# A change to a kernel

A Trainium2 kernel in raw Bass. Each change is traced through the code before it is run; then its result is given, and at the end why.

## The inputs

From the reference program:

~~~python
kernel_name = 'mk_prb_d1_jaxref_r8_713634'
_drawn_inputs = setup_inputs
def setup_inputs(seed: int=0):
    np.random.seed(seed)
    _w = jnp.asarray
    def _L0_attn_setup():
        import math
        import jax, jax.numpy as jnp
        import numpy as np
        D_MODEL = 128
        N_HEADS = 16
        HEAD_DIM = D_MODEL // N_HEADS
        def build_rope_cache(seq_len, head_dim):
            half = head_dim // 2
            inv_freq = 1.0 / 10000.0 ** (jnp.arange(half, dtype=jnp.float32) / half)
            pos = jnp.arange(seq_len, dtype=jnp.float32)
            angles = jnp.outer(pos, inv_freq)
            return (jnp.cos(angles)[None, None], jnp.sin(angles)[None, None])
        def apply_rope(x, cos, sin):
            half = x.shape[-1] // 2
            x1, x2 = (x[..., :half], x[..., half:])
            return jnp.concatenate((x1 * cos - x2 * sin, x1 * sin + x2 * cos), axis=-1)
        key = jax.random.key(seed)
        ks = jax.random.split(key, 5)
        B, S = (2, 256)
        bound = 1.0 / math.sqrt(D_MODEL)
        x = jax.random.normal(ks[0], (B, S, D_MODEL), dtype=jnp.float32)
        qkv_w = jax.random.uniform(ks[1], (3 * D_MODEL, D_MODEL), minval=-bound, maxval=bound, dtype=jnp.float32)
        qkv_b = jax.random.uniform(ks[2], (3 * D_MODEL,), minval=-bound, maxval=bound, dtype=jnp.float32)
        out_w = jax.random.uniform(ks[3], (D_MODEL, D_MODEL), minval=-bound, maxval=bound, dtype=jnp.float32)
        out_b = jax.random.uniform(ks[4], (D_MODEL,), minval=-bound, maxval=bound, dtype=jnp.float32)
        return {'x': x, 'qkv_w': qkv_w, 'qkv_b': qkv_b, 'out_w': out_w, 'out_b': out_b}
    _L0_attn_in = _L0_attn_setup()
    def _L0_ffn_setup():
        import jax, jax.numpy as jnp
        import numpy as np
        TOP_K = 2
        key = jax.random.key(seed)
        ks = jax.random.split(key, 6)
        B, S, D, F, E = (2, 256, 128, 512, 8)
        sd = 1.0 / np.sqrt(D)
        sf = 1.0 / np.sqrt(F)
        return {'x': jax.random.normal(ks[0], (B, S, D), jnp.float32), 'gate_w': jax.random.normal(ks[1], (D, E), jnp.float32) * sd, 'w1': jax.random.normal(ks[2], (E, D, F), jnp.float32) * sd, 'b1': jax.random.normal(ks[3], (E, F), jnp.float32) * 0.01, 'w2': jax.random.normal(ks[4], (E, F, D), jnp.float32) * sf, 'b2': jax.random.normal(ks[5], (E, D), jnp.float32) * 0.01}
    _L0_ffn_in = _L0_ffn_setup()
    _d = {'L0_attn_x': _L0_attn_in['x'], 'L0_attn_qkv_w': _L0_attn_in['qkv_w'], 'L0_attn_qkv_b': _L0_attn_in['qkv_b'], 'L0_attn_out_w': _L0_attn_in['out_w'], 'L0_attn_out_b': _L0_attn_in['out_b'], 'L0_ffn_gate_w': _L0_ffn_in['gate_w'], 'L0_ffn_w1': _L0_ffn_in['w1'], 'L0_ffn_b1': _L0_ffn_in['b1'], 'L0_ffn_w2': _L0_ffn_in['w2'], 'L0_ffn_b2': _L0_ffn_in['b2']}
    _x0 = _d['L0_attn_x']
    _d['L0_attn_x'] = jax.random.normal(jax.random.fold_in(jax.random.key(seed), 1), (8, 512, 128), dtype=_x0.dtype)
    del _x0
    return _d
def setup_inputs(seed=0):
    import zlib
    import numpy as np
    out = dict(_drawn_inputs(seed))
    spreads = {}
    factors = {'L0_ffn_b1': 8.0, 'L0_ffn_b2': 8.0}
    for name, (base, spread) in spreads.items():
        noise = np.random.default_rng([zlib.crc32(name.encode()), seed]).standard_normal(out[name].shape)
        drawn = base * np.exp(spread * noise) if base else spread * noise
        out[name] = jnp.asarray(drawn.astype(out[name].dtype))
    for name, factor in factors.items():
        out[name] = (out[name] * factor).astype(out[name].dtype)
    return out
~~~

## The kernel

This version passes the check below. Parts that the changes do not touch are left out, as marked.

~~~python
import math
from contextlib import ExitStack
import numpy as np
import concourse.bass as bass
from concourse import mybir
F32 = mybir.dt.float32
F32R = mybir.dt.float32r
U32, I32 = mybir.dt.uint32, mybir.dt.int32
BF16 = mybir.dt.bfloat16
ALU = mybir.AluOpType
ACT = mybir.ActivationFunctionType
AX = mybir.AxisListType
NB, S, D = 8, 512, 128
H, HD = 16, 8
HALF = HD // 2
P = 128
TJ = S // P
NT = NB * TJ
G = 4
NI = H // G
E, F = 8, 512
EPS = 1e-5
SCALE = 1.0 / math.sqrt(HD)
NEG = -1e38
SLOTS = 2
ST_BANKS = 3
N_AT = 5
PAIRS = 6
CHUNKS = [[(0, 0, 512)], [(0, 1, 384)], [(0, 2, 256), (256, 3, 128)]]
CHUNK_AT, CHUNK_W = [0, 512, 896], [512, 384, 384]
PW = sum(CHUNK_W)
BLOCKS = (2 * NB * S + E * (P - 1)) // P + 1
TURN = 8
ROOM = 4
BLOCKS += -BLOCKS % TURN
FC = F // P
EXPERTS_AT = 4
SCATTERS = 6
GATHERS = 2 * NT // (NB - EXPERTS_AT) // NI
CLEAR = 6
PIECES = 5 * 16
def rope_tables():
    inv = (1.0 / 10000.0 ** (np.arange(HALF, dtype=np.float32) / np.float32(HALF))).astype(np.float32)
    angle = np.outer(np.arange(S, dtype=np.float32), inv).astype(np.float32)
    cos, sin = np.cos(angle).T, np.sin(angle).T
    cos8 = np.concatenate([cos, cos], 0)
    sin8 = np.concatenate([-sin, sin], 0)
    return np.tile(np.stack([cos8, sin8], 1), (H, 1, 1)).astype(np.float32)
def routing_tables():
    return np.concatenate([np.tile(np.arange(E, 0, -1), (P, 1)), np.tile(np.arange(BLOCKS), (P, 1)),
                           np.ones((P, P)), np.triu(np.ones((P, P)), 1)], 1).astype(np.float32)
def pair_at(at):
    return divmod(PAIRS - 1 - at, 3)
class Batch:
    def __init__(self, n, turn=None):
        self.n, self.turn = n, turn
    def at(self, count, each):
        return count if self.turn is None else self.turn * int(2 * each) + count
    def plus(self, k):
        return Batch(self.n + k, self.turn)
def slots_of(n):
    more, most = n + 1 < NB, n + 2 < NB
    extras = [("", False), ("", False), ("", False), ("OP", n > 0)]
    out = []
    for i in range(NI):
        pairs = [[("S", i, p)] if more else [] for p in range(PAIRS)]
        if not more and i == 0:
            pairs[1] = [("S", i, 1)]
        name, there = extras[i]
        nv = ([("N", i)] if i > 0 or n > 0 else []) + (["V"] if i == 3 and more else [])
        for p in range(PAIRS):
            if p == N_AT:
                out += nv
            out += pairs[p]
            if p == 3 and there:
                out.append(name)
    return out
def ring_of(n):
    out = []
    for i in range(NI):
        for pair in range(PAIRS):
            out += [("T", i, pair, h) for h in range(2)]
            if pair in (3, 4) and i < 2 and n + 2 < NB:
                out.append(("QK"[i], pair - 3))
            if pair == 4 and i == 2 and n > 0:
                out.append("AT")
    return out
RING_PRO = [("QK"[k], h, b) for b in range(2) for k in range(2) for h in range(2)]
RING_START = [len(RING_PRO)]
for _n in range(NB):
    RING_START.append(RING_START[-1] + len(ring_of(_n)))
RING_FULL = len(ring_of(1))
def ring(key, b=None, where=None):
    if where == "pro":
        return RING_PRO.index(key)
    if where == "epi":
        return RING_START[NB]
    return b.at(RING_START[b.n] + ring_of(b.n).index(key), RING_FULL)
def _s(i):
    return [("S", i, p) for p in range(PAIRS)]
PRO = [("XT", 0), ("XT", 1), ("V", 0), ("XT", 2), ("XT", 3)] + _s(0)
PRO += [("XT", b) for b in range(4, NB)] + ["GT"] + _s(1) + ["GL"] + _s(2) + ["CT"] + _s(3)
EPI = ["N", "OP"]
START = [len(PRO)]
for _n in range(NB):
    START.append(START[-1] + len(slots_of(_n)))
FULL = len(slots_of(1))
assert all(len(slots_of(n)) == FULL for n in range(1, NB - 2))
def slot(key, b=None, where=None):
    if where == "pro":
        s = PRO.index(key)
    elif where == "epi":
        s = START[NB] + EPI.index(key)
    else:
        s = START[b.n] + slots_of(b.n).index(key)
        return s % SLOTS, b.at(s // SLOTS + 1, FULL / SLOTS)
    return s % SLOTS, s // SLOTS + 1
def block_kernel(nc, x, wqkv, qkb, vb, wo, ob, rope, gw, w1, w2, b2, route, out):
    ctx = ExitStack()
    with ctx:
        def sb(name, shape, dt=F32):
            return ctx.enter_context(nc.sbuf_tensor(name, shape, dt))
        def sem(name):
            return ctx.enter_context(nc.semaphore(name))
# ... lines 125 to 163 left out
        def parts(room, *shapes):
            views, at = [], 0
            for shape in shapes:
                n = math.prod(shape)
                v = room[:, at:at + n]
                views.append(v if len(shape) == 1 else v.rearrange("p (a b) -> p a b", a=shape[0]) if len(shape) == 2
                             else v.rearrange("p (a b c) -> p a b c", a=shape[0], b=shape[1]))
                at += n
            return views
# ... lines 173 to 176 left out
        YB = 4
# ... lines 178 to 189 left out
        st = ctx.enter_context(nc.psum_tensor("st", [P, ST_BANKS, 512], F32))
        wk = ctx.enter_context(nc.psum_tensor("wk", [P, SLOTS, 2, 512], F32))
        po = ctx.enter_context(nc.psum_tensor("po", [P, 512], F32))
        h_ps, y_ps, xT_ps = [st[:, k] for k in range(2)], [st[:, 2], po], [wk[:, k, 0] for k in range(2)]
        xg_dram = nc.dram_tensor("xg_dram", (BLOCKS * P, D), F32, kind="Internal").ap()
        y_dram = nc.dram_tensor("y_dram", (BLOCKS * P, D), F32, kind="Internal").ap()
# ... lines 196 to 218 left out
        results_added = sem("results_added")
# ... lines 220 to 269 left out
        m_dram = nc.dram_tensor("m_dram", (NI, 2, G * TJ, P), F32, kind="Internal").ap()
        N_CONST = 4 * 16
        def wait(eng, s, v):
            if not (isinstance(v, int) and v <= 0):
                eng.wait_ge(s, v)
        def loops(eng, step, experts):
            for n in range(NB):
                if n == EXPERTS_AT:
                    experts()
                step(Batch(n))
        class Block:
            def __init__(self, n, turn=None):
                self.n, self.turn, self.p, self.q = n, turn, n % 2, n % ROOM
            def plus(self, v):
                return self.times(1, v)
            def times(self, v, c=0):
                return self.n * v + c if self.turn is None else self.turn * (TURN * v) + (self.n * v + c)
            def landed(self, c=0):
                v = 16 * (self.n // ROOM + 1 + c)
                return v if self.turn is None else self.turn * (16 * (TURN // ROOM)) + v
            def later(self, v):
                return Block(self.n + v, self.turn)
        def blocks(eng, body, ahead):
            for n in range(TURN):
                body(Block(n), True)
            with eng.Fori(1, BLOCKS // TURN - 1) as turn:
                for n in range(TURN):
                    body(Block(n, turn), True)
            for n in range(BLOCKS - TURN, BLOCKS):
                body(Block(n), n + ahead < BLOCKS)
        def expert_of(eng, k):
            at = k.plus(0)
            return eng.value_load(expert[0:1, at:at + 1] if isinstance(at, int) else expert[0:1, bass.ds(at, 1)],
                                  min_val=0, max_val=E - 1)
        def experts_stored(eng):
            for q in range(ROOM):
                eng.wait_ge(y_stored[q], 16 * (BLOCKS // ROOM))
        block = ctx.enter_context(nc.Block())
        @block.sync
        def _(sp):
            for b in range(NB):
                if b == 2:
                    sp.wait_ge(weights_loaded, 32)
                sp.dma_start(acc[:, TJ * b:TJ * b + TJ, :], x_v[:, b]).then_inc(x_loaded[b], 16)
            def stack(b, i):
                p = b.n % 2
                if b.n >= 2:
                    sp.wait_ge(st_full, ring(("T", i, PAIRS - 1, 1), b.plus(-2)) + 1)
                wait(sp, split, b.at(2 * b.n + 2, 2))
                wait(sp, stacked[i], b.at(PIECES * b.n, PIECES))
                src = slice(32 * i, 32 * i + 32)
                both = stacks[p][:, :, i, :]
                for dst, what in ((both[0:P:4, 0], halves[src, 2]), (both[0:P:4, 1], halves[src, 1]),
                                  (both[1:P:4], halves[src, 2:4]), (both[2:P:4], halves[src, 0:2]),
                                  (both[3:P:4, 0], zeros[:, :])):
                    sp.dma_start(dst.bitcast(F32), what.bitcast(F32)).then_inc(stacked[i], 16)
            def put_mrows(b, i):
                wait(sp, mrow_done, b.at(NI * b.n + i + 1, NI))
                sp.dma_start(m_dram[i].rearrange("r (g j) t -> (g j) r t", g=G),
                             mrow[i][:, :, :].bitcast(F32)).then_inc(mstored, 16)
                sp.wait_ge(mstored, b.at(16 * (NI * b.n + i + 1), 16 * NI))
                wait(sp, mrows[i], b.at(32 * b.n, 32))
                sp.wait_ge(stacked[i], b.at(PIECES * (b.n + 1), PIECES))
                for r in range(2):
                    sp.dma_start(stack_q[b.n % 2][3 + 4 * r:P:32, i, :].bitcast(F32),
                                 m_dram[i, r].rearrange("(g j) t -> g (j t)", g=G)).then_inc(mrows[i], 16)
            sp.wait_ge(zeros_set, 1)
            sp.wait_ge(ones_set, 2)
            for i in range(NI):
                stack(Batch(0), i)
            sp.wait_ge(blank_set, 1)
            for k in range(0, BLOCKS, CLEAR):
                sp.dma_start(xg_dram[k * P:(k + CLEAR) * P, :].rearrange("(k p) d -> p k d", p=P),
                             blank[:, :, :]).then_inc(slots_cleared, 16)
            put_mrows(Batch(0), 0)
            for i in range(NI):
                stack(Batch(1), i)
            for i in range(1, NI - 1):
                put_mrows(Batch(0), i)
            def load(k):
                wait(sp, block_turned, k.plus(1 - ROOM))
                at = k.times(P)
                src = xg_dram[at:at + P, :] if isinstance(at, int) else xg_dram[bass.ds(at, P), :]
                sp.dma_start(xg[k.q][:, :], src).then_inc(block_loaded[k.q], 16)
            def postponed(b, i):
                return b.n == EXPERTS_AT - 1 and i == NI - 1
            def step(b):
                for i in range(NI):
                    if b.n == EXPERTS_AT - 1 and i == NI - 2:
                        sp.wait_ge(tokens_scattered, 16 * 2 * NT)
                        for n in range(ROOM):
                            load(Block(n))
                    if i == 0:
                        put_mrows(b, NI - 1)
                    elif b.n + 1 < NB and not postponed(b, i):
                        put_mrows(b.plus(1), i - 1)
                    if b.n + 2 < NB and not postponed(b, i):
                        stack(b.plus(2), i)
            def experts():
                blocks(sp, step_x, ROOM)
                store(Block(BLOCKS - 2))
                store(Block(BLOCKS - 1))
                put_mrows(Batch(EXPERTS_AT), NI - 2)
                stack(Batch(EXPERTS_AT + 1), NI - 1)
            def store(k):
                sp.wait_ge(y_ready, k.plus(1))
                at = k.times(P)
                dst = y_dram[at:at + P, :] if isinstance(at, int) else y_dram[bass.ds(at, P), :]
                sp.dma_start(dst, y[k.q][:, :]).then_inc(y_stored[k.q], 16)
            def step_x(k, more):
                if more:
                    load(k.later(ROOM))
                if k.turn is not None or k.n >= 2:
                    store(k.later(-2))
            loops(sp, step, experts)
            sp.wait_ge(results_added, 2 * NT)
            sp.wait_ge(acc_done, NB - 1)
            last = TJ * (NB - 1)
            sp.dma_start(out_v[:, 0:last, :], acc[:, 0:last, :]).then_inc(out_stored, 16)
            sp.wait_ge(acc_done, NB)
            sp.dma_start(out_v[:, last:, :], acc[:, last:, :]).then_inc(out_stored, 16)
            sp.wait_ge(out_stored, 32)
        @block.gpsimd
        def _(pool):
            nc.gpsimd.memset(ident[:, :], 0.0).then_inc(pool_consts_set, 1)
            nc.gpsimd.memset(half[:, :], -0.5).then_inc(pool_consts_set, 1)
            pool.wait_ge(pool_consts_set, 2)
            nc.gpsimd.affine_select(out=ident[:, :], in_=ident[:, :], pattern=[[-1, P]], compare_op=ALU.not_equal,
                                    fill=1.0, base=0, channel_multiplier=1).then_inc(ident_ready, 1)
            def root(b):
                pool.wait_ge(variance_ready, b + 1)
                nc.gpsimd.tensor_tensor(rstd[:, TJ * b:TJ * b + TJ], rstd[:, TJ * b:TJ * b + TJ], half[:, :],
                                        ALU.pow).then_inc(rstd_ready, 1)
            root(0)
# ... lines 404 to 417 left out
            def rope_qk(b, k):
                key = ("QK"[k], 1)
                pool.wait_ge(st_free, (ring(key, b.plus(-2)) if b.n > 1 else ring((*key, b.n), None, "pro")) + 1)
                wait(pool, split, b.at(2 * b.n, 2))
                a_, b_ = ev[:, 2 * k], ev[:, 2 * k + 1]
                nc.gpsimd.tensor_tensor(a_, a_, rope_sb[:, 0], ALU.mult).then_inc(rope_products, 1)
                nc.gpsimd.tensor_tensor(b_, b_, rope_sb[:, 1], ALU.mult).then_inc(rope_products, 1)
                pool.wait_ge(rope_products, b.at(4 * b.n + 2 * k + 2, 4))
                nc.gpsimd.tensor_tensor(qk[:, k], a_, b_, ALU.add).then_inc(roped, 1)
# ... lines 427 to 429 left out
            root(7)
            rope_qk(Batch(1), 0)
            rope_qk(Batch(1), 1)
            pool.wait_ge(consts_loaded, N_CONST)
            for b in range(NB):
# ... lines 435 to 438 left out
            def link(ins):
                links[0] += 1
                ins.then_inc(rank_step, 1)
                pool.wait_ge(rank_step, links[0])
            pool.wait_ge(counts_ready, 2)
            a, step, upto = 0, 1, sums[2]
            while step < NT:
                nc.gpsimd.tensor_copy(sums[a][:, 0:step, :], upto[:, 0:step, :])
                link(nc.gpsimd.tensor_tensor(sums[a][:, step:, :], upto[:, step:, :], upto[:, :NT - step, :], ALU.add))
                upto, a, step = sums[a], 1 - a, 2 * step
            rank = sums[a]
            link(nc.gpsimd.tensor_tensor(rank[:, :, :], upto[:, :, :], sums[2][:, :, :], ALU.subtract))
            link(nc.gpsimd.tensor_tensor(rank[:, :, :], rank[:, :, :], sums[3][:, :, :], ALU.add))
            pool.wait_ge(starts_ready, 1)
            link(nc.gpsimd.tensor_tensor(rank[:, :, :], rank[:, :, :], starts[:, :].unsqueeze(1).to_broadcast([P, NT, E]), ALU.add))
            for c in range(2):
                link(nc.gpsimd.tensor_tensor(picked[:, c], rank[:, :, :], chosen[:, c], ALU.mult))
# ... lines 456 to 461 left out
            def scatter(n):
                t, c = divmod(n, 2)
                nc.gpsimd.indirect_dma_start(xg_dram[:, :], bass.IndirectOffsetOnAxis(place[:, c, t:t + 1], 0),
                                             xn[:, t, :], None).then_inc(tokens_scattered, 16)
            def gather(n):
                t, c = divmod(n, 2)
                wait(pool, results_added, n - YB + 1)
                nc.gpsimd.indirect_dma_start(yg[:, n % YB, :], None, y_dram[:, :],
                                             bass.IndirectOffsetOnAxis(place[:, c, t:t + 1], 0)).then_inc(results_gathered[n % YB], 16)
            def step(b):
                for i in range(NI):
                    gpar = i % 2
                    period = NI * b.n + i
                    for u in range(PAIRS):
                        c, gp = u % 3, u // 3
                        pool.wait_ge(st_free, ring(("T", i, u, 1), b) + 1)
                        at = CHUNK_AT[c]
                        if c < 2:
                            v = probs[gpar][:, 2 * gp:2 * gp + 2, at:at + P]
                            pat = [[0, 2], [1, P]]
                            nc.gpsimd.affine_select(out=v, in_=v, pattern=pat, compare_op=ALU.is_ge, fill=0.0,
                                                    base=0, channel_multiplier=-1).then_inc(masked, 1)
                        else:
                            for k in range(2):
                                v = probs[gpar][:, 2 * gp:2 * gp + 2, at + 256 * k:at + 256 * k + P]
                                last = nc.gpsimd.affine_select(out=v, in_=v, pattern=[[0, 2], [1, P]],
                                                               compare_op=ALU.is_ge, fill=0.0, base=0,
                                                               channel_multiplier=-1)
                                last.then_inc(masked, 1)
                    if i < 2 and b.n + 2 < NB:
                        rope_qk(b.plus(2), i)
                    if b.n < EXPERTS_AT:
                        if period == 0:
                            pool.wait_ge(places_ready, 1)
                            pool.wait_ge(slots_cleared, 16 * (BLOCKS // CLEAR))
                        for n in range(SCATTERS * period, min(SCATTERS * (period + 1), 2 * NT)):
                            scatter(n)
                    else:
                        for n in range(GATHERS):
                            gather(GATHERS * (period - NI * EXPERTS_AT) + n)
            loops(pool, step, lambda: experts_stored(pool))
        @block.scalar
        def _(act):
            def evac_qk(b, k, where=None, halves=range(2)):
                wait(act, roped, b.at(2 * (b.n - 1) + k + 1, 2))
                if b.n == EXPERTS_AT + 2:
                    experts_stored(act)
                for h in halves:
                    n = ring(("QK"[k], h, b.n), None, where) if where else ring(("QK"[k], h), b.plus(-2))
                    m = 2 * k + h
                    act.wait_ge(st_full, n + 1)
                    nc.scalar.activation(ev[:, m], st[:, n % ST_BANKS, :], ACT.Identity, bias=qkb_sb[:, m:m + 1]).then_inc(st_free, 1)
            def evac_plain(key, b, where, dst, done, count):
                w, n = slot(key, b, where)
                act.wait_ge(wk_full[w], n)
                nc.scalar.activation(dst, wk[:, w, 0, :], ACT.Copy).then_inc(done, 1)
                act.wait_ge(done, count)
                act.sem_inc(wk_free[w], 1)
            nc.scalar.dma_start(w_sb[:, :], wqkv).then_inc(weights_loaded, 16)
            nc.scalar.dma_start(qkb_sb[:, :], qkb).then_inc(weights_loaded, 16)
            nc.scalar.dma_start(rope_sb[:, :, :], rope).then_inc(rope_loaded, 16)
            nc.scalar.dma_start(vb_sb[:, :], vb.partition_broadcast(P)).then_inc(consts_loaded, 16)
            nc.scalar.dma_start(gw_sb[:, :], gw).then_inc(consts_loaded, 16)
            nc.scalar.dma_start(ob_sb[:, :], ob.partition_broadcast(P)).then_inc(consts_loaded, 16)
            nc.scalar.dma_start(wo_sb[:, :], wo).then_inc(consts_loaded, 16)
            nc.scalar.dma_start(table[:, :], route).then_inc(routing_loaded, 16)
            for b in range(2):
                evac_plain(("XT", b), None, "pro", xnT[:, S * b:S * b + S], xnT_ready, b + 1)
            act.wait_ge(weights_loaded, 32)
            for b in range(2):
                evac_qk(Batch(b), 0, "pro")
                evac_qk(Batch(b), 1, "pro")
            for b in range(2, NB):
                evac_plain(("XT", b), None, "pro", xnT[:, S * b:S * b + S], xnT_ready, b + 1)
            def evac_o(b, i):
                act.wait_ge(pv_done, b.at(NI * b.n + i + 1, NI))
                if NI * b.n + i >= 2:
                    of, at = divmod(NI * b.n + i - 1, NI)
                    w, n = slot(("N", at), Batch(of))
                    act.wait_ge(wk_full[w], n)
                nc.scalar.activation(o_sb[i % 2][:, :], po[:, :], ACT.Copy).then_inc(o_evac, 1)
            def evac_at(b, key_b, where):
                if b.n > 0:
                    w, n = slot("OP", b)
                    act.wait_ge(wk_full[w], n)
                n = ring("AT", key_b, where)
                act.wait_ge(st_full, n + 1)
                nc.scalar.activation(attnT[:, :], st[:, n % ST_BANKS, :], ACT.Copy).then_inc(st_free, 1)
            def exps(b, i, pair):
                gp, c = divmod(pair, 3)
                group = NI * b.n + i
                if pair == 0:
                    wait(act, pv_done, b.at(group - 1, NI))
                if pair == 0 and group == 1:
                    act.wait_ge(shares_ready, 1)
# ... lines 557 to 559 left out
                for h in range(2):
                    n = ring(("T", i, pair, h), b)
                    act.wait_ge(st_full, n + 1)
                    nc.scalar.activation(probs[i % 2][:, 2 * gp + h, at:at + w], st[:, n % ST_BANKS, 0:w],
                                         ACT.Exp, scale=SCALE).then_inc(st_free, 1)
            def step(b):
                most = b.n + 2 < NB
                for i in range(NI):
                    if b.n == EXPERTS_AT - 1 and i == 2:
                        act.wait_ge(tokens_scattered, 16 * 2 * NT)
                        nc.scalar.dma_start(w1_sb[:, :, :], w1).then_inc(w1_loaded, 16)
                    exps(b, i, 0)
                    exps(b, i, 1)
                    exps(b, i, 2)
                    if i > 0 or b.n > 0:
                        evac_o(b if i else b.plus(-1), (i - 1) % NI)
                    if b.n == EXPERTS_AT - 1 and i == 3:
                        nc.scalar.dma_start(w2_sb[:, :, 0:F], w2).then_inc(w2_loaded, 16)
                        nc.scalar.dma_start(w2_sb[:, :, F:], b2.partition_broadcast(P)).then_inc(w2_loaded, 16)
                    exps(b, i, 3)
                    if i < 2 and most:
                        evac_qk(b.plus(2), i, halves=(0,))
                    exps(b, i, 4)
                    if i < 2 and most:
                        evac_qk(b.plus(2), i, halves=(1,))
                    if i == 2 and b.n > 0:
                        evac_at(b.plus(-1), b, None)
                    exps(b, i, 5)
            def turn(k):
                act.wait_ge(block_turned, k.plus(1))
                wait(act, up_done, k.plus(-1))
                nc.scalar.activation(xgT[k.p][:, :], xT_ps[k.p][:, 0:P], ACT.Copy).then_inc(xgT_ready, 1)
            def gelu(k):
                act.wait_ge(up_done, k.plus(1))
                act.wait_ge(w1_copied, k.plus(1))
                wait(act, down_done, k.plus(-1))
                for c in range(FC):
                    last = nc.scalar.activation(h[k.p][:, c, :], h_ps[k.p][:, c * P:c * P + P], ACT.Gelu,
                                                bias=w1_e[k.p][:, F + c:F + c + 1])
                last.then_inc(gelu_done, 1)
            def step_x(k, more):
                if more:
                    turn(k.later(2))
                if k.turn is not None or k.n + 1 < BLOCKS:
                    gelu(k.later(1))
            def experts():
                act.wait_ge(split, 2 * (EXPERTS_AT + 2))
                turn(Block(0))
                turn(Block(1))
                gelu(Block(0))
                blocks(act, step_x, 2)
                act.wait_ge(y_ready, BLOCKS)
# ... lines 612 to 622 left out
        def _(dve):
# ... lines 624 to 628 left out
            def measure(b):
                dve.wait_ge(x_loaded[b], 16)
                for t in range(TJ * b, TJ * b + TJ):
                    nc.vector.bn_stats(stats[:, t, :], acc[:, t, :]).then_inc(bn_stats_done, 1)
                dve.wait_ge(bn_stats_done, TJ * (b + 1))
                for t in range(TJ * b, TJ * b + TJ):
                    nc.vector.bn_aggr(mv[:, t, :], stats[:, t, :]).then_inc(moments_ready, 1)
                dve.wait_ge(moments_ready, TJ * (b + 1))
                nc.vector.tensor_scalar_add(rstd[:, TJ * b:TJ * b + TJ], mv[:, TJ * b:TJ * b + TJ, 1],
                                            EPS).then_inc(variance_ready, 1)
            def normalise(b):
                dve.wait_ge(rstd_ready, b + 1)
                for t in range(TJ * b, TJ * b + TJ):
                    nc.vector.tensor_scalar(xn[:, t, :], acc[:, t, :], mv[:, t, 0:1], rstd[:, t:t + 1],
                                            ALU.subtract, ALU.mult).then_inc(xn_ready, 1)
            def rope_qk(b, k):
                key = ("QK"[k], 1)
                dve.wait_ge(st_free, (ring(key, b.plus(-2)) if b.n > 1 else ring((*key, b.n), None, "pro")) + 1)
                wait(dve, split, b.at(2 * b.n, 2))
                a_, b_ = ev[:, 2 * k], ev[:, 2 * k + 1]
                nc.vector.tensor_tensor(a_, a_, rope_sb[:, 0], ALU.mult).then_inc(rope_products, 1)
                nc.vector.tensor_tensor(b_, b_, rope_sb[:, 1], ALU.mult).then_inc(rope_products, 1)
                dve.wait_ge(rope_products, b.at(4 * b.n + 2 * k + 2, 4))
                nc.vector.tensor_tensor(qk[:, k], a_, b_, ALU.add).then_inc(roped, 1)
            def split_qk(b, k):
                dve.wait_ge(roped, b.at(2 * b.n + k + 1, 2))
                for p in range(NI):
                    wait(dve, stacked[p], b.at(PIECES * b.n, PIECES))
                nc.vector.tensor_copy(high[k], qk[:, k]).then_inc(high_ready, 1)
                dve.wait_ge(high_ready, b.at(2 * b.n + k + 1, 2))
                nc.vector.tensor_tensor(low[k], qk[:, k], high[k].bitcast(F32), ALU.subtract).then_inc(split, 1)
            def put_v(b, key, key_b, where):
                bank, n = slot(key, key_b, where)
                dve.wait_ge(wk_full[bank], n)
                wait(dve, pv_done, b.at(NI * (b.n - 1), NI))
                src = wk[:, bank, 0, :].rearrange("p (j h d) -> p j h d", j=TJ, h=H)
                bias = vb_sb[:, :].rearrange("p (h d) -> p h d", h=H).unsqueeze(1).to_broadcast([P, TJ, H, HD])
                nc.vector.tensor_tensor(v32[b.n % 2][:, :, :, 0:HD], src, bias, ALU.add).then_inc(v_ready, 1)
                dve.wait_ge(v_ready, b.at(b.n + 1, 1))
                dve.sem_inc(wk_free[bank], 1)
            def maxima(b, key_b, i, at, where=None, turns=False):
                gp, c = pair_at(at)
                if at == 0:
                    wait(dve, maxima_turned, b.at(NI * b.n + i - 1, NI))
                w, n = slot(("S", i, at), key_b, where)
                dve.wait_ge(wk_full[w], n)
                g = slice(2 * gp, 2 * gp + 2)
# ... lines 676 to 679 left out
                if turns:
                    nc.vector.tensor_reduce(dst, src, AX.X, ALU.max, negate=True).then_inc(first_reduced, 1)
                else:
                    nc.vector.tensor_reduce(dst, src, AX.X, ALU.max, negate=True).then_inc(wk_free[w], 1)
                if at == PAIRS - 1:
                    dve.wait_ge(wk_free[w], n)
                    nc.vector.tensor_copy(nm[i % 2][:, :, 0], part[i % 2][:, :, 0]).then_inc(nm_done, 1)
                    nc.vector.tensor_tensor(nm[i % 2][:, :, 1], part[i % 2][:, :, 1], part[i % 2][:, :, 2],
                                            ALU.min).then_inc(nm_done, 1)
            def max_rows(b, key, key_b, i, where):
                w, n = slot(key, key_b, where)
                dve.wait_ge(wk_full[w], n)
                wait(dve, mrows[i], b.at(32 * b.n, 32))
                src = wk[0:G * TJ, w, 0, 3 * P:4 * P]
                nc.vector.tensor_copy(mrow[i][:, 0, :], src).then_inc(mrow_high_ready, 1)
                dve.wait_ge(mrow_high_ready, b.at(NI * b.n + i + 1, NI))
                nc.vector.tensor_tensor(mrow[i][:, 1, :], src, mrow[i][:, 0, :].bitcast(F32),
                                        ALU.subtract).then_inc(mrow_done, 1)
                dve.wait_ge(mrow_done, b.at(NI * b.n + i + 1, NI))
                dve.sem_inc(wk_free[w], 1)
            def norm(b, key, key_b, i, where=None):
                bank, n = slot(key, key_b, where)
                dve.wait_ge(wk_full[bank], n)
                src = wk[:, bank, 0, :].rearrange("p (j g c) -> p j g c", j=TJ, g=G)
                nc.vector.reciprocal(rec[:, :, :], src[:, :, :, HD]).then_inc(reciprocals_ready, 1)
                dve.wait_ge(reciprocals_ready, b.at(NI * b.n + i + 1, NI))
                if i == 0:
                    if b.n > 1:
                        dve.wait_ge(st_full, ring("AT", b.plus(-1)) + 1)
                dst = attn[b.n % 2][:, :, 32 * i:32 * i + 32].rearrange("p j (g d) -> p j g d", g=G)
                nc.vector.tensor_tensor(dst, src[:, :, :, 0:HD], rec[:, :, :].unsqueeze(3).to_broadcast([P, TJ, G, HD]),
                                        ALU.mult).then_inc(attn_done, 1)
                dve.wait_ge(attn_done, b.at(NI * b.n + i + 1, NI))
                dve.sem_inc(wk_free[bank], 1)
            def add_out(b, key_b, where=None):
                bank, n = slot("OP", key_b, where)
                dve.wait_ge(wk_full[bank], n)
                wait(dve, results_added, GATHERS * (NI * (b.n + 1 - EXPERTS_AT) + 2) if key_b else 2 * NT)
                row = b.at(TJ * b.n, TJ)
                t = acc[:, row:row + TJ, :] if isinstance(row, int) else acc[:, bass.ds(row, TJ), :]
                nc.vector.tensor_tensor(t, wk[:, bank, 0, :].rearrange("p (j d) -> p j d", j=TJ), t,
                                        ALU.add).then_inc(acc_done, 1)
                dve.wait_ge(acc_done, b.at(b.n + 1, 1))
                dve.sem_inc(wk_free[bank], 1)
            b0, b1 = Batch(0), Batch(1)
            measure(0)
            measure(1)
            normalise(0)
            measure(2)
            normalise(1)
            measure(3)
            normalise(2)
            measure(4)
            normalise(3)
            dve.wait_ge(rope_loaded, 16)
            rope_qk(b0, 0)
            split_qk(b0, 0)
            rope_qk(b0, 1)
            split_qk(b0, 1)
            dve.wait_ge(consts_loaded, N_CONST)
            put_v(b0, ("V", 0), None, "pro")
            measure(5)
            normalise(4)
            measure(6)
            normalise(5)
            measure(7)
            normalise(6)
            normalise(7)
            def first_maxima(i, places=range(PAIRS)):
                for pair in places:
                    turns = pair == 1 and i > 0
                    maxima(b0, None, i, pair, "pro", turns)
                    if turns:
                        dve.wait_ge(first_reduced, i)
                        max_rows(b0, ("S", i, 1), None, i - 1, "pro")
# ... lines 755 to 760 left out
            for half in range(2):
                nc.vector.tensor_copy(logits[:, half * NT // 2:(half + 1) * NT // 2, :].rearrange("p (b j) e -> p b j e", j=TJ),
                                      wk[:, bank, half, :].rearrange("p (j b x) -> p b j x", j=TJ, b=4)[:, :, :, 0:E]).then_inc(logits_ready, 1)
            dve.wait_ge(logits_ready, 2)
# ... lines 765 to 767 left out
            def link(ins):
                links[0] += 1
                ins.then_inc(routing_step, 1)
                dve.wait_ge(routing_step, links[0])
            def along_e(v):
                return v.unsqueeze(2).to_broadcast([P, NT, E])
            prefers = prefer.unsqueeze(1).to_broadcast([P, NT, E])
            dve.wait_ge(routing_loaded, 16)
            scores = logits
            def choose(c, scores):
                link(nc.vector.tensor_reduce(best[:, c], scores[:, :, :], AX.X, ALU.max))
                link(nc.vector.tensor_tensor(tmp[:, :, :], scores[:, :, :], along_e(best[:, c]), ALU.is_equal))
                link(nc.vector.tensor_tensor(tmp[:, :, :], tmp[:, :, :], prefers, ALU.mult))
                link(nc.vector.tensor_reduce(share[:, c], tmp[:, :, :], AX.X, ALU.max))
                link(nc.vector.tensor_tensor(chosen[:, c], prefers, along_e(share[:, c]), ALU.is_equal))
            choose(0, logits)
# ... lines 784 to 800 left out
            link(nc.vector.tensor_copy(starts[:, :], ends[0][:, :]))
            b, step = 0, 1
            while step < E:
                nc.vector.tensor_copy(ends[1 - b][:, 0:step], ends[b][:, 0:step])
                link(nc.vector.tensor_tensor(ends[1 - b][:, step:], ends[b][:, step:], ends[b][:, :E - step], ALU.add))
                b, step = 1 - b, 2 * step
            link(nc.vector.tensor_tensor(starts[:, :], ends[b][:, :], starts[:, :], ALU.subtract))
            nc.vector.tensor_scalar(starts[:, :], starts[:, :], float(P), None, ALU.mult).then_inc(starts_ready, 1)
# ... lines 809 to 818 left out
            def copy_w1(k, e):
                wait(dve, gelu_done, k.plus(-1))
                nc.vector.tensor_copy(w1_e[k.p][:, :], w1_sb[:, bass.ds(e, 1), :].squeeze(1)).then_inc(w1_copied, 1)
            def copy_w2(k, e):
                wait(dve, y_ready, k.plus(-1))
                nc.vector.tensor_copy(w2_e[k.p][:, :], w2_sb[:, bass.ds(e, 1), :].squeeze(1)).then_inc(w2_copied, 1)
            def finish(k):
                dve.wait_ge(down_done, k.plus(1))
                wait(dve, y_stored[k.q], k.landed(-1))
                nc.vector.tensor_tensor(y[k.q][:, :], y_ps[k.p][:, 0:D], w2_e[k.p][:, F:], ALU.add).then_inc(y_ready, 1)
            def step_x(k, more):
                if more:
                    e = expert_of(dve, k.later(2))
                    copy_w1(k.later(2), e)
                finish(k)
                if more:
                    copy_w2(k.later(2), e)
            def experts():
                dve.wait_ge(split, 2 * (EXPERTS_AT + 2))
                dve.wait_ge(w1_loaded, 16)
                first = [(k, expert_of(dve, k)) for k in (Block(0), Block(1))]
                for k, e in first:
                    copy_w1(k, e)
                dve.wait_ge(w2_loaded, 2 * 16)
                for k, e in first:
                    copy_w2(k, e)
                blocks(dve, step_x, 2)
            def add_expert(n):
                t, c = divmod(n, 2)
                dve.wait_ge(results_gathered[n % YB], 16 * (n // YB + 1))
                wait(dve, results_added, n)
                nc.vector.scalar_tensor_tensor(acc[:, t, :], yg[:, n % YB, :], share[:, c, t:t + 1], acc[:, t, :],
                                               ALU.mult, ALU.add).then_inc(results_added, 1)
            def step(b):
                more, most = b.n + 1 < NB, b.n + 2 < NB
                for i in range(NI):
                    for pair in range(PAIRS):
                        if pair == N_AT and (i > 0 or b.n > 0):
                            norm(b if i else b.plus(-1), ("N", i), b, (i - 1) % NI)
                        if pair == N_AT and i == 3 and more:
                            put_v(b.plus(1), "V", b, None)
                        if more:
                            maxima(b.plus(1), b, i, pair, None, pair == 1)
                        if pair == 1 and more:
                            dve.wait_ge(first_reduced, b.at(NI * b.n + i + NI, NI))
                        if pair == 1 and (more or i == 0):
                            max_rows(b if i == 0 else b.plus(1), ("S", i, 1), b, (i - 1) % NI, None)
                        if pair == 2 and i in (1, 2) and most:
                            split_qk(b.plus(2), i - 1)
                        if pair == 3 and i == 3 and b.n > 0:
                            add_out(b.plus(-1), b)
                    period = NI * (b.n - EXPERTS_AT) + i - 1
                    if period >= 0:
                        for n in range(GATHERS * period, GATHERS * (period + 1)):
                            add_expert(n)
            loops(dve, step, experts)
            for n in range(2 * NT - GATHERS, 2 * NT):
                add_expert(n)
            norm(Batch(NB - 1), "N", None, NI - 1, "epi")
            add_out(Batch(NB - 1), None, "epi")
        @block.tensor
        def _(pe):
            def fill(key, b, where=None):
                bank, n = slot(key, b, where)
                wait(pe, wk_free[bank], n - 1)
                return bank
            def scores(b, key_b, i, at, where=None, turns=None, beside=None):
                if beside is not None:
                    n = ring(("T", i, at, 0), beside)
                    if at == 0:
                        pe.wait_ge(mrows[i], beside.at(32 * (beside.n + 1), 32))
                    pe.wait_ge(st_free, n + 2 - ST_BANKS)
                if key_b is not None or where is not None:
                    w = fill(("S", i, at), key_b, where)
                if turns is not None:
                    of, ti = turns
                    pe.wait_ge(nm_done, of.at(2 * (NI * of.n + ti + 1), 2 * NI))
                    last = nc.tensor.matmul(wk[0:G * TJ, w, 0, 3 * P:4 * P], nm[ti % 2][:, :, :].rearrange("p g j -> p (g j)"),
                                            ident[:, :], start=True, stop=True, skip_group_check=True)
                    last.then_inc(maxima_turned, 1)
                    if b.n >= NB:
                        pe.wait_ge(maxima_turned, of.at(NI * of.n + ti + 1, NI))
                        pe.sem_inc(wk_full[w], 1)
                gp, c = pair_at(at)
                by_q = ([(P, 1), (0, 0)] if c == 0 else [(0, c + 1)]) if b.n < NB and (key_b or where) else []
                by_k = CHUNKS[at % 3][::-1] if beside is not None else []
                for piece in range(2):
                    if piece < len(by_k):
# ... lines 907 to 931 left out
            def weigh(b, i, tiles):
                pe.wait_ge(masked, b.at(8 * (NI * b.n + i) + (5 if tiles[-1] == 0 else 6 if tiles[-1] == 1 else 8), 8 * NI))
                if 0 in tiles:
                    if i == 0:
                        pe.wait_ge(v_ready, b.at(b.n + 1, 1))
                    wait(pe, o_evac, b.at(NI * b.n + i, NI))
                for c in range(3):
                    for at, kt, w in CHUNKS[c]:
# ... lines 940 to 945 left out
                if TJ - 1 in tiles:
                    last.then_inc(pv_done, 1)
            def turn_o(b, key, key_b, i, where=None):
                pe.wait_ge(o_evac, b.at(NI * b.n + i + 1, NI))
                bank = fill(key, key_b, where)
                for j in range(TJ):
                    last = nc.tensor.transpose(wk[:, bank, 0, j * P:j * P + P], o_sb[i % 2][:, j * P:j * P + P], ident[:, :])
                last.then_inc(wk_full[bank], 1)
            def project(b, k, where=None, halves=range(2)):
                pe.wait_ge(xnT_ready, b.n + 1)
                for h in halves:
                    m = 2 * k + h
                    n = ring(("QK"[k], h, b.n), None, where) if where else ring(("QK"[k], h), b.plus(-2))
                    wait(pe, st_free, n + 1 - ST_BANKS)
                    nc.tensor.matmul(st[:, n % ST_BANKS, :], w_sb[:, m * D:m * D + D], xnT[:, S * b.n:S * b.n + S],
                                     start=True, stop=True).then_inc(st_full, 1)
            def project_v(b, key, key_b, where=None):
                pe.wait_ge(xnT_ready, b.n + 1)
                bank = fill(key, key_b, where)
                for j in range(TJ):
                    last = nc.tensor.matmul(wk[:, bank, 0, j * D:j * D + D], xnT[:, S * b.n + j * P:S * b.n + j * P + P],
                                            w_sb[:, 4 * D:5 * D], start=True, stop=True)
                last.then_inc(wk_full[bank], 1)
            def turn_attn(b, key_b, where=None):
                pe.wait_ge(attn_done, b.at(NI * (b.n + 1), NI))
                n = ring("AT", key_b, where)
                pe.wait_ge(st_free, n + 1 - ST_BANKS)
                for j in range(TJ):
                    last = nc.tensor.transpose(st[:, n % ST_BANKS, j * P:j * P + P], attn[b.n % 2][:, j, :], ident[:, :])
                last.then_inc(st_full, 1)
            def project_out(b, key_b, where=None):
                pe.wait_ge(st_free, ring("AT", key_b.plus(0) if key_b else None, where) + 1)
                bank = fill("OP", key_b, where)
                for j in range(TJ):
                    last = nc.tensor.matmul(wk[:, bank, 0, j * D:j * D + D], attnT[:, j * P:j * P + P], wo_sb[:, :],
                                            start=True, stop=True)
                last.then_inc(wk_full[bank], 1)
            def turn_x(b):
                pe.wait_ge(xn_ready, TJ * (b + 1))
                bank = fill(("XT", b), None, "pro")
                for j in range(TJ):
                    last = nc.tensor.transpose(wk[:, bank, 0, j * P:j * P + P], xn[:, TJ * b + j, :], ident[:, :])
                last.then_inc(wk_full[bank], 1)
# ... lines 989 to 997 left out
            def wait_stack(b, i):
                pe.wait_ge(stacked[i], b.at(PIECES * (b.n + 1), PIECES))
            def first_scores(i):
                wait_stack(Batch(0), i)
                for pair in range(PAIRS):
                    scores(Batch(0), None, i, pair, "pro", (Batch(0), i - 1) if pair == 1 and i > 0 else None)
# ... lines 1004 to 1029 left out
            nc.tensor.matmul(wk[:, bank, 0, 0:NT * E], ones, flat, start=True, stop=True)
            nc.tensor.matmul(wk[:, bank, 0, NT * E:2 * NT * E], above, flat, start=True, stop=True).then_inc(wk_full[bank], 1)
            first_scores(3)
            def step(b):
                more, most = b.n + 1 < NB, b.n + 2 < NB
                b1, b2 = b.plus(1), b.plus(2)
                for i in range(NI):
                    prev, weighs = (b if i else b.plus(-1)), i > 0 or b.n > 0
                    if more:
                        wait_stack(b1, i)
                    for pair in range(PAIRS):
                        if pair == N_AT and weighs:
                            turn_o(prev, ("N", i), b, (i - 1) % NI)
                        if pair == N_AT and i == 3 and more:
                            project_v(b1, "V", b)
                        turned = (b if i == 0 else b1, (i - 1) % NI) if pair == 1 and (more or i == 0) else None
                        scores(b1, b if more or turned else None, i, pair, None, turned, beside=b)
                        if pair < 3 and weighs:
                            weigh(prev, (i - 1) % NI, ((0,), (1,), (2, 3))[pair])
                        if pair in (3, 4) and i < 2 and most:
                            project(b2, i, halves=(pair - 3,))
                        if pair == 3 and i == 3 and b.n > 0:
                            project_out(b.plus(-1), b)
                        if pair == 4 and i == 2 and b.n > 0:
                            turn_attn(b.plus(-1), b)
            def turn_xg(k):
                pe.wait_ge(block_loaded[k.q], k.landed())
                wait(pe, xgT_ready, k.plus(-1))
                nc.tensor.transpose(xT_ps[k.p][:, 0:P], xg[k.q][:, :], ident[:, :]).then_inc(block_turned, 1)
            def up(k):
                pe.wait_ge(w1_copied, k.plus(1))
                pe.wait_ge(xgT_ready, k.plus(1))
                wait(pe, gelu_done, k.plus(-1))
                for c in range(FC):
                    last = nc.tensor.matmul(h_ps[k.p][:, c * P:c * P + P], w1_e[k.p][:, c * P:c * P + P], xgT[k.p][:, :],
                                            start=True, stop=True)
                last.then_inc(up_done, 1)
            def down(k):
                pe.wait_ge(w2_copied, k.plus(1))
                pe.wait_ge(gelu_done, k.plus(1))
                wait(pe, y_ready, k.plus(-1))
                for c in range(FC):
                    last = nc.tensor.matmul(y_ps[k.p][:, 0:D], h[k.p][:, c, :], w2_e[k.p][:, c * D:c * D + D],
                                            start=c == 0, stop=c == FC - 1)
                last.then_inc(down_done, 1)
            def step_x(k, more):
                if more:
                    turn_xg(k.later(2))
                if k.turn is not None or k.n + 1 < BLOCKS:
                    up(k.later(1))
                down(k)
            def experts():
                pe.wait_ge(st_free, RING_START[EXPERTS_AT])
                pe.wait_ge(o_evac, NI * EXPERTS_AT - 1)
                for k in range(SLOTS):
                    pe.wait_ge(wk_free[k], len(range(k, START[EXPERTS_AT], SLOTS)))
                turn_xg(Block(0))
                turn_xg(Block(1))
                up(Block(0))
                blocks(pe, step_x, 2)
                pe.wait_ge(y_ready, BLOCKS)
# ... lines 1091 to 1096 left out
def kernel(**inputs):
# ... lines 1098 to 1123 left out
    for name, a in named.items():
        a = _np.ascontiguousarray(a)
        arrays[f"in_{name}_dram"] = a
        args.append(nc.dram_tensor(f"in_{name}_dram", a.shape, _mybir.dt.from_np(a.dtype), kind="ExternalInput").ap())
    args.append(nc.dram_tensor("out_0_dram", (NB, S, D), _mybir.dt.float32, kind="ExternalOutput").ap())
# ... lines 1129 to 1132 left out
~~~

## The check

Each version is built for the chip and then run in the instruction-level simulator with its race detector on. The run must end, and the outputs must be finite and agree with the reference within bounds. A version can fail by a data race, a semaphore race, a deadlock, NaN or inf, wrong values, a read of memory that it has not written, or a refusal by the build. The simulator fills memory that was never written with NaN and refuses most reads of bytes that still belong to an earlier tile. The race detector takes semaphore waits and drains, with what follows from them, as order. Queue order serves between TensorE's matmuls and transposes, except in the row-tile case below; on another engine it does not order a compute instruction's write after an earlier compute instruction's read, whatever the distance. It also counts as data races, when nothing orders them, two engines on one PSUM bank and 32-partition quadrant, reads included; two matmuls from different row tiles of one tiling mode into one bank and quadrant; and two Pool instructions in which different Q7 cores both read or both write the same 16 partitions, the cores being counted from each operand's start partition. A wait on an engine's compute instruction covers its earlier compute instructions. Most reads of SBUF or PSUM bytes last written under another tensor's name are refused, padding included.

## Change 1, to the kernel above

~~~diff
--- before.py
+++ after.py
@@ -35,10 +35,14 @@
 BLOCKS += -BLOCKS % TURN
 FC = F // P
 EXPERTS_AT = 4
-SCATTERS = 6
-GATHERS = 2 * NT // (NB - EXPERTS_AT) // NI
+SCATTERS = 5
+GATHERS = 3, 3, 5, 5
 CLEAR = 6
 PIECES = 5 * 16
+def gathers_before(step, i):
+    if i < 0:
+        step, i = step - 1, i + NI
+    return max(0, sum(GATHERS) * (step - EXPERTS_AT) + sum(GATHERS[:i]))
 def rope_tables():
     inv = (1.0 / 10000.0 ** (np.arange(HALF, dtype=np.float32) / np.float32(HALF))).astype(np.float32)
     angle = np.outer(np.arange(S, dtype=np.float32), inv).astype(np.float32)
@@ -497,8 +501,8 @@
                         for n in range(SCATTERS * period, min(SCATTERS * (period + 1), 2 * NT)):
                             scatter(n)
                     else:
-                        for n in range(GATHERS):
-                            gather(GATHERS * (period - NI * EXPERTS_AT) + n)
+                        for n in range(gathers_before(b.n, i), gathers_before(b.n, i + 1)):
+                            gather(n)
             loops(pool, step, lambda: experts_stored(pool))
         @block.scalar
         def _(act):
@@ -714,7 +718,7 @@
             def add_out(b, key_b, where=None):
                 bank, n = slot("OP", key_b, where)
                 dve.wait_ge(wk_full[bank], n)
-                wait(dve, results_added, GATHERS * (NI * (b.n + 1 - EXPERTS_AT) + 2) if key_b else 2 * NT)
+                wait(dve, results_added, gathers_before(b.n + 1, NI - 1) if key_b else 2 * NT)
                 row = b.at(TJ * b.n, TJ)
                 t = acc[:, row:row + TJ, :] if isinstance(row, int) else acc[:, bass.ds(row, TJ), :]
                 nc.vector.tensor_tensor(t, wk[:, bank, 0, :].rearrange("p (j d) -> p j d", j=TJ), t,
@@ -867,12 +871,10 @@
                             split_qk(b.plus(2), i - 1)
                         if pair == 3 and i == 3 and b.n > 0:
                             add_out(b.plus(-1), b)
-                    period = NI * (b.n - EXPERTS_AT) + i - 1
-                    if period >= 0:
-                        for n in range(GATHERS * period, GATHERS * (period + 1)):
-                            add_expert(n)
+                    for n in range(gathers_before(b.n, i - 1), gathers_before(b.n, i)):
+                        add_expert(n)
             loops(dve, step, experts)
-            for n in range(2 * NT - GATHERS, 2 * NT):
+            for n in range(2 * NT - GATHERS[-1], 2 * NT):
                 add_expert(n)
             norm(Batch(NB - 1), "N", None, NI - 1, "epi")
             add_out(Batch(NB - 1), None, "epi")
~~~

### Trace

**Step 1: the hunks in order.**
- Constants: `SCATTERS` goes from 6 to 5. `GATHERS` goes from the integer 2*32//4//4 = 4 to the tuple `3, 3, 5, 5`. A helper `gathers_before(step, i)` is added.
- Pool `step`: the gathers of a period become `range(gathers_before(b.n, i), gathers_before(b.n, i + 1))`. It touches `yg`, `results_gathered[n % YB]` and waits on `results_added`.
- DVE `add_out`: the threshold on `results_added` becomes `gathers_before(b.n + 1, NI - 1)`. It touches `acc` and `results_added`.
- DVE `step`: the adds after slot period i become `range(gathers_before(b.n, i - 1), gathers_before(b.n, i))`.
- DVE tail: the last `GATHERS[-1]` = 5 adds. No tile shape or PSUM bank changes.

**Step 2: do 5 scatters a period cover 64 scatters?**
`2 * NT` = 64. Period 0 issues 0..4, period 6 issues 30..34, period 12 issues `range(60, min(65, 64))` = 60..63. Periods 13 to 15 start at 65 or later and are empty. Previously the last scatters were in period 10. `tokens_scattered` still reaches 64*16 = 1024, the value in `16 * 2 * NT`.

Could a consumer block the producer? Sync waits for 1024 at b.n = 3, i = 2, and Activation does so at b.n = 3, i = 2 before `exps(b, 2, 0)`. Period 12 is b.n = 3, i = 0. To issue its scatters, Pool needs `st_free` of the "T" tiles of i = 0, all of which Activation frees before its own i = 2. No cycle forms there. The consumers printed (`load`, the `w1_sb` DMA) still follow the full count. Which buffers share bytes with `xn` is partly in omitted allocation lines, so nothing more is claimed about aliasing.

**Step 3: the helper's values.**
`sum(GATHERS)` = 16. For step 4: i = 0 gives 0, i = 1 gives 3, i = 2 gives 6, i = 3 gives 11, i = 4 gives 16. For i = -1 it becomes step 3, i = 3: -16 + 11 = -5, clamped to 0. Step 5: i = -1 gives 11, i = 0 gives 16. Step 7: i = 3 gives 59, i = 4 gives 64. Slices `GATHERS[:4]` are in bounds. For Pool, period 4/0 gathers 0..2, 4/1 gathers 3..5, 4/2 gathers 6..10, 4/3 gathers 11..15, and 7/3 gathers 59..63. All 64 are issued once.

**Step 4: five gathers against four buffers.**
`gather(n)` waits `results_added` >= n - YB + 1. In period 4/2, gather(10) needs 7, thus `add_expert(6)`. That add is placed at the end of DVE's i = 3. Pool therefore stands in period 4/2 until DVE nears the end of i = 3, and Pool's masks for i = 3 are delayed.

Does DVE's i = 3 need those masks? `norm` for i = 2 needs `turn_o`, which needs `pv_done` of group 2. That needs the masks of i = 2, issued by Pool before the gathers. Activation's `exps` of i = 3 waits on earlier `pv_done` and on `st_full` in the printed lines. `split_qk` waits on `roped`, and `rope_qk(b.plus(2), i)` precedes the gathers in its period. So this coupling alone does not close a loop; it depends on DVE reaching the end of i = 3.

**Step 5: where the adds now lie on DVE.**
- Step 4, end of i = 0: `range(0, 0)`, none.
- End of i = 1: `range(0, 3)`, adds 0..2, so `results_added` = 3.
- End of i = 2: `range(3, 6)`, adds 3..5, so `results_added` = 6.
- End of i = 3: `range(6, 11)`, adds 6..10.
- Step 5, end of i = 0: `range(11, 16)`.
- Step 7, end of i = 3: `range(54, 59)`; the tail does 59..63.

The partition of 0..63 is exact, and the buffer index and count `16 * (n // YB + 1)` depend only on n. The add order itself closes.

**Step 6: does `add_out`'s threshold match its place?**
The call is `if pair == 3 and i == 3 and b.n > 0: add_out(b.plus(-1), b)`. Inside, `b.n + 1` is the caller's step, and `key_b` is a `Batch` object, which is truthy. In caller's step 4 the wait is for `gathers_before(4, 3)` = 11.

At pair 3 of i = 3, DVE has run the adds at the ends of i = 0, 1 and 2 only, so the count is 6 by step 5. Adds 6..10 stand later in the same queue, after the pair loop of i = 3. The old threshold was 4*(4*(4 - 4) + 2) = 8, and the old adds by that point were periods 0 and 1, again 8. The old index was therefore period 2, where the new one is period 3.

Can another engine raise `results_added`? Its printed increment is in `add_expert`, called by DVE's `step` and DVE's tail. Pool only waits on it, and Sync waits on it at the end. An engine that blocks on a semaphore whose missing increments come only from its own later instructions never proceeds.

**Step 7: earlier steps.**
For caller's step 1 the threshold is max(0, -48 + 11) = 0, for step 2 max(0, -32 + 11) = 0, for step 3 max(0, -5) = 0. `wait` skips these. The experts phase runs before step 4 and uses none of the altered counts except `tokens_scattered`. The first nonzero case is step 4, on every schedule.

**Step 8: who else stops.**
DVE stands before the `add_out` of step 4. Pool stands at gather(10), needing 7 with 6 present. Gathers 6..9 need at most 6 and can go out, but their adds do not run. PE and Activation then lack `wk_free` and masks. Sync's final `results_added` >= 64 is not met.

**Step 9: weighing.**
The scatter count, gather partition and buffer reuse close. The raised `add_out` threshold does not: 11 is required where 6 is attainable, in the first gathering step, regardless of timing. No printed altered access gives an earlier race. The forecast is a hang of DVE at `add_out` in step 4.

Verdict before the run: it deadlocks (chance of passing: 2 in 100).

### Result

The version deadlocked.

~~~text
DeadlockException: Deadlock detected!
simulate(): machine quiescent with 16 timeline(s) still parked — deadlock:
  Core 0: DVE waits for an instruction of its own.
  The program has branches, so an instruction said to be still to come may never run.
  Core 0: DVE is stuck at I-4942 (TensorTensor, kernel.py:724): results_added (Sem131) is 6 and must be >= 11. DVE I-4965 (TensorScalarPtr, kernel.py:854) would add 1, but comes 13 instructions after this wait, on the same engine; 57 more instructions would add to it.
  Core 0: ACT is stuck at I-2797 (Activation, kernel.py:567): st_full (Sem165) is 270 and must be >= 271. PE I-7983 (Matmult, kernel.py:913) would add 1, but comes 14 instructions after I-7967, where PE
~~~

## Trying a fix

Step 6 found it: DVE's wait at kernel.py:724 has `results_added` at 6 against 11, the increment being DVE's own I-4965. The ACT line, cut at its end, shows a downstream stall. The threshold must be the preceding adds' total, `gathers_before(step, NI - 2)`.

~~~diff
--- before.py
+++ after.py
@@ -719,5 +719,5 @@
                 bank, n = slot("OP", key_b, where)
                 dve.wait_ge(wk_full[bank], n)
-                wait(dve, results_added, gathers_before(b.n + 1, NI - 1) if key_b else 2 * NT)
+                wait(dve, results_added, gathers_before(b.n + 1, NI - 2) if key_b else 2 * NT)
                 row = b.at(TJ * b.n, TJ)
                 t = acc[:, row:row + TJ, :] if isinstance(row, int) else acc[:, bass.ds(row, TJ), :]
~~~

The thresholds become 6, 22, 38 and 54, exactly the adds queued before `add_out` in steps 4 to 7, so it still follows every earlier add. The new risk is a later cycle through the four `yg` buffers: `gather(10)` waits for add 6 at the end of i = 3, and `gather(15)` for add 11 in the next step. The masks and ropes needed to reach those adds precede the gathers, and the pattern repeats every 16. Left-out lines keep some doubt. Chance of passing: 92 in 100.

The patched version passed the check.

The run confirms that the patched `add_out` threshold lets DVE pass and that the uneven gathers with `SCATTERS` at 5 complete; the patched version was not run on a chip. The patch cures the fault and gives up no part of the change. The try says the threshold "must be the preceding adds' total". For `acc` that holds in step 7, where adds 48 to 53 touch rows 24 to 26 of batch 6; in steps 4 to 6 the rows are disjoint, so a lower threshold would serve there too.

## Why change 1 failed

The rule comes from the code: an engine cannot pass a wait whose missing increments come only from its own later instructions. What protected these lines before was agreement in place. The old threshold `GATHERS * (NI * (b.n + 1 - EXPERTS_AT) + 2)` counted two periods of the step, the two whose adds precede the call.

A chip would hang too: the code makes the wait unsatisfiable, which the Trainium skill's page Debugging Trainium Hangs lists as a usual cause.

The trace in hindsight. The forecast of a hang was right. Step 6 decided it; step 5 supplied the count.

Step 8 is partly false: "PE and Activation then lack `wk_free` and masks". No printed Activation line waits on `wk_free` or `masked`; the message has Activation on `st_full`. Masks are not what PE lacks either. `RING_START[4]` is 219 and i = 3 of step 4 starts at ring entry 260, so 270 filled tiles put PE past the scores of pair 4. The `weigh` calls of that period, at pairs 0 to 2, are behind it.

Step 4's coupling of five gathers with four buffers is borne out: the patched version keeps 3, 3, 5, 5 and ends. The scatter count of step 2 is supported in the same way by `SCATTERS = 5`.

To carry over. When a change moves increments or alters a wait threshold, count for each trip the increments that the waiting engine has issued by that exact point of its own queue, and add those that other engines can make without passing that wait. The threshold must not exceed that total.
